# QKV projection and head attention: host-packed weight tiles, reordered tokens, and a new slab layout for qT, kT and vT

A Trainium2 kernel in raw Bass for eight cores, reviewed for correctness before it was run.

## The reference

~~~python
import numpy as np
import jax
import jax.numpy as jnp
def _softmax(x, axis=-1):
    return jax.nn.softmax(x, axis=axis)
def _gelu(x):
    return jax.nn.gelu(x, approximate=True)
def _silu(x):
    return jax.nn.silu(x)
def _sigmoid(x):
    return jax.nn.sigmoid(x)
def _layernorm(x, axis=-1, eps=1e-5):
    m = jnp.mean(x, axis=axis, keepdims=True)
    v = jnp.var(x, axis=axis, keepdims=True)
    return (x - m) / jnp.sqrt(v + eps)
def _scatter_add(tgt, idx, src, axis=0):
    return tgt.at[idx].add(src)
def _segment_sum(src, seg, n):
    return jax.ops.segment_sum(src, seg, n)
kernel_name = 'mk_seq_preln_d1_jaxref_2048_523892'
def setup_inputs(seed: int = 0):
    np.random.seed(seed)
    _w = jnp.asarray
    def _L0_attn_setup():
        import jax, jax.numpy as jnp
        import numpy as np
        DIM = 2048
        N_HEAD = 16
        HEAD_DIM = DIM // N_HEAD
        key = jax.random.key(seed)
        k1, k2, k3 = jax.random.split(key, 3)
        B, N = (8, 4096)
        x = jax.random.normal(k1, (B, N, DIM), dtype=jnp.float32)
        w_qkv = jax.random.normal(k2, (3 * DIM, DIM), dtype=jnp.float32) * DIM ** (-0.5)
        w_proj = jax.random.normal(k3, (DIM, DIM), dtype=jnp.float32) * DIM ** (-0.5)
        return {'x': x, 'w_qkv': w_qkv, 'w_proj': w_proj}
    _L0_attn_in = _L0_attn_setup()
    def _L0_ffn_setup():
        import jax, jax.numpy as jnp
        import numpy as np
        LHS_BITS = 8
        RHS_BITS = 8
        def fake_quant(x, bits, axes):
            qmax = 2.0 ** (bits - 1) - 1.0
            amax = jnp.max(jnp.abs(x), axis=axes, keepdims=True)
            scale = jnp.where(amax > 0, amax / qmax, jnp.ones_like(amax))
            q = jnp.clip(jnp.round(x / scale), -qmax, qmax) * scale
            return x + jax.lax.stop_gradient(q - x)
        key = jax.random.key(seed)
        k1, k2, k3 = jax.random.split(key, 3)
        B, S, D, F = (4, 2048, 2048, 2048)
        x = jax.random.normal(k1, (B, S, D), dtype=jnp.float32)
        kernel = jax.random.normal(k2, (D, F), dtype=jnp.float32) * (1.0 / np.sqrt(D))
        bias = jax.random.normal(k3, (F,), dtype=jnp.float32) * 0.02
        return {'x': x, 'kernel': kernel, 'bias': bias}
    _L0_ffn_in = _L0_ffn_setup()
    _d = {
        "L0_attn_x": _L0_attn_in["x"],
        "L0_attn_w_qkv": _L0_attn_in["w_qkv"],
        "L0_attn_w_proj": _L0_attn_in["w_proj"],
        "L0_ffn_kernel": _L0_ffn_in["kernel"],
        "L0_ffn_bias": _L0_ffn_in["bias"],
    }
    _x0 = _d["L0_attn_x"]
    _d["L0_attn_x"] = jax.random.normal(jax.random.fold_in(jax.random.key(seed), 1), (1, 8192, 2048), dtype=_x0.dtype)
    del _x0
    return _d
def reference(L0_attn_x, L0_attn_w_qkv, L0_attn_w_proj, L0_ffn_kernel, L0_ffn_bias):
    def _L0_attn_ref(x, w_qkv, w_proj):
        import jax, jax.numpy as jnp
        import numpy as np
        DIM = 2048
        N_HEAD = 16
        HEAD_DIM = DIM // N_HEAD
        B, N, D = x.shape
        H, hd = (N_HEAD, HEAD_DIM)
        qkv = (x @ w_qkv.T).reshape(B, N, 3, H, hd)
        q, k, v = (qkv[:, :, 0], qkv[:, :, 1], qkv[:, :, 2])
        scale = hd ** (-0.5)
        att = jnp.einsum('bnid,bnjd->bnij', q, k) * scale
        att = jax.nn.softmax(att, axis=-1)
        out = jnp.einsum('bnij,bnjd->bnid', att, v)
        out = out.transpose(0, 2, 1, 3).reshape(B, N, D)
        return out @ w_proj.T
    def _L0_ffn_ref(x, kernel, bias):
        import jax, jax.numpy as jnp
        import numpy as np
        LHS_BITS = 8
        RHS_BITS = 8
        def fake_quant(x, bits, axes):
            qmax = 2.0 ** (bits - 1) - 1.0
            amax = jnp.max(jnp.abs(x), axis=axes, keepdims=True)
            scale = jnp.where(amax > 0, amax / qmax, jnp.ones_like(amax))
            q = jnp.clip(jnp.round(x / scale), -qmax, qmax) * scale
            return x + jax.lax.stop_gradient(q - x)
        bq = fake_quant(bias, RHS_BITS, -1)
        xq = fake_quant(x, LHS_BITS, -1)
        kq = fake_quant(kernel, RHS_BITS, 0)
        y = jnp.einsum('bsd,df->bsf', xq, kq)
        y = y + bq[None, None, :]
        y = jax.nn.relu(y)
        return fake_quant(y, LHS_BITS, -1)
    x = L0_attn_x
    x = x + _L0_attn_ref(_layernorm(x, axis=-1), L0_attn_w_qkv, L0_attn_w_proj)
    x = x + _L0_ffn_ref(_layernorm(x, axis=-1), L0_ffn_kernel, L0_ffn_bias)
    return x
~~~

## The kernel before

This version passed the check below.

Parts that the change does not touch are left out, as marked.

~~~python
import numpy as np
import ml_dtypes
import concourse.bass as bass
import concourse.mybir as mybir
from concourse.bass_utils import run_bass_kernel_spmd
BF = ml_dtypes.bfloat16
F32 = mybir.dt.float32
BF16 = mybir.dt.bfloat16
I32 = mybir.dt.int32
AF = mybir.ActivationFunctionType
ALU = mybir.AluOpType
AX = mybir.AxisListType
NL, D, H, HD, E = 1024, 2048, 16, 128, 6144
NT, NC, NE, NG = 8, 16, 48, 32
SCALE = float(HD) ** -0.5
EPS = 1e-5
GUARD = 1e-30
Q = 1.0 / 127.0
MAGIC = 12582912.0
INV_D = 1.0 / D
PHASES = 5
def build_program():
    nc = bass.Bass("TRN2", target_bir_lowering=False)
    d_xatt = nc.dram_tensor("x_att", [NL, D], F32, kind="ExternalInput").ap()
    d_xres = nc.dram_tensor("x_res", [NL, D], F32, kind="ExternalInput").ap()
    d_wqkvT = nc.dram_tensor("wqkvT", [D, E], F32, kind="ExternalInput").ap()
    d_wpT = nc.dram_tensor("wpT", [D, D], F32, kind="ExternalInput").ap()
    d_wkT = nc.dram_tensor("wkT", [D, D], F32, kind="ExternalInput").ap()
    d_bias = nc.dram_tensor("bias", [1, D], F32, kind="ExternalInput").ap()
    d_ident = nc.dram_tensor("ident", [128, 128], BF16, kind="ExternalInput").ap()
    d_mask = nc.dram_tensor("mask", [128, 512], BF16, kind="ExternalInput").ap()
    d_out = nc.dram_tensor("out", [NL, D], F32, kind="ExternalOutput").ap()
    BASE = 16640
    def A(name, shape, dt, offset):
        return nc.alloc_sbuf_tensor_at(name, shape, dt, offset=BASE + offset)
    aT = A("aT", [128, 16384], BF16, offset=0)
    xr = A("xr", [128, 16384], F32, offset=0)
    qT = A("qT", [128, 16384], BF16, offset=65536)
    kT = A("kT", [128, 16384], BF16, offset=98304)
    vT = A("vT", [128, 16384], BF16, offset=131072)
    xbuf = [A(f"xbuf{i}", [128, 2048], F32, offset=65536 + 8192 * i) for i in range(2)]
    abuf = [A(f"abuf{i}", [128, 2048], BF16, offset=81920 + 4096 * i) for i in range(2)]
    junkA = A("junkA", [128, 2048], F32, offset=90112)
    qk = A("qk", [128, 32768], BF16, offset=65536)
    wpb = A("wpb", [128, 16384], BF16, offset=131072)
    xqs = [A(f"xqs{i}", [128, 2048], BF16, offset=131072 + 4096 * i) for i in range(2)]
    itile = A("itile", [128, 2048], I32, offset=139264)
    bqi = A("bqi", [128, 2048], I32, offset=139264)
    junkG2 = A("junkG2", [128, 2048], F32, offset=147456)
    ttile = A("ttile", [128, 2048], F32, offset=155648)
    bias_b = A("bias_b", [128, 2048], F32, offset=155648)
    sT = A("sT", [128, 16384], BF16, offset=163840)
    xu2 = A("xu2", [128, 2048], F32, offset=163840)
    xi32 = A("xi32", [128, 2048], I32, offset=172032)
    qx = A("qx", [128, 2048], BF16, offset=180224)
    bqb = A("bqb", [128, 2048], F32, offset=184320)
    wqb = [A(f"wqb{i}", [128, 2048], BF16, offset=198240 + 4096 * i) for i in range(3)]
    Ebuf = [A(f"Ebuf{i}", [128, 512], BF16, offset=0 + 1024 * i) for i in range(2)]
    Embuf = [A(f"Embuf{i}", [128, 512], BF16, offset=2048 + 1024 * i) for i in range(2)]
    Abuf = [A(f"Abuf{i}", [128, 512], BF16, offset=4096 + 1024 * i) for i in range(2)]
    aTTbuf = [A(f"aTTbuf{i}", [128, 512], BF16, offset=6144 + 1024 * i) for i in range(2)]
    V8buf = [A(f"V8buf{i}", [128, 512], BF16, offset=8192 + 1024 * i) for i in range(2)]
    ktb = [A(f"ktb{i}", [128, 1024], F32, offset=198240 + 4096 * i) for i in range(2)]
    ktc = [A(f"ktc{i}", [128, 1024], F32, offset=32768 + 4096 * i) for i in range(2)]
    kti = [A(f"kti{i}", [128, 1024], I32, offset=198240 + 4096 * i) for i in range(2)]
    kqb = [A(f"kqb{i}", [128, 1024], BF16, offset=206432 + 2048 * i) for i in range(3)]
    ident = A("ident", [128, 128], BF16, offset=196608)
    mask4 = A("mask4", [128, 512], BF16, offset=196864)
    cols = A("cols", [128, 88], F32, offset=197888)
    bnbuf = A("bnbuf", [128, 24], F32, offset=212608)
    mn0buf = A("mn0buf", [128, 8], F32, offset=212576)
    def C_S4(p):
        return cols[:, 32 + 4 * p:36 + 4 * p]
    def C_R4(p):
        return cols[:, 40 + 4 * p:44 + 4 * p]
    pF = [nc.alloc_psum_tensor(f"pF{i}", [128, 512], F32) for i in range(4)]
    pH = [nc.alloc_psum_tensor(f"pH{i}", [128, 512], BF16) for i in range(4)]
    sems, cnt = {}, {}
    def S_(name):
        if name not in sems:
            sems[name] = nc.semaphore(name).__enter__()
            cnt[name] = 0
        return sems[name]
    def inc(instr, name, k=1):
        h = S_(name)
        instr.then_inc(h, k)
        cnt[name] += k
        return (name, cnt[name])
    def wt(eng, handle):
        eng.wait_ge(S_(handle[0]), handle[1])
    def col(i):
        return cols[:, i:i + 1]
    def ecopy(eng, dst, srcap):
        if hasattr(eng, "tensor_copy"):
            return eng.tensor_copy(dst, srcap)
        return eng.copy(dst, srcap)
    h_sk = {}
    with nc.Block() as blk:
        def _bEvac(eng, nb, semname, extra=None):
            for e in range(NE):
                if extra is not None and 8 <= e < 40:
                    extra(eng, e - 8)
                eng.wait_ge(S_("bMM"), e + 1)
                sec, head = e // 16, e % 16
                dstT = (qT, kT, vT)[sec]
                dst = dstT.rearrange("p (m b t i) -> p i b t m",
                                     m=16, b=8, t=8, i=16)[
                    :, head, 4 * nb:4 * nb + 4, :, :]
                src = pF[2 * (e % 2) + nb][:, :].rearrange(
                    "p (b t m) -> p b t m", b=4, t=8, m=16)
                inc(ecopy(eng, dst, src), semname)
        def _p1unit(v, i):
            ft, hh = i // 2, i % 2
            v.wait_ge(S_(f"fKt1{i % 2}"), 16 * (i // 2 + 1))
            h1 = inc(v.reduce_max(col(84 + hh), ktc[i % 2][:, :], AX.X,
                                  apply_absolute_value=True), "fK1")
            if hh == 1:
                wt(v, h1)
                h_cb = inc(v.tensor_tensor(col(84), col(84), col(85),
                                           ALU.max), "selfV")
                wt(v, h_cb)
                h_s = inc(v.tensor_scalar(cols[:, 48 + ft:49 + ft],
                                          col(84), Q, GUARD, ALU.mult,
                                          ALU.max), "selfV")
                wt(v, h_s)
                h_sk[ft] = inc(v.reciprocal(cols[:, 64 + ft:65 + ft],
                                            cols[:, 48 + ft:49 + ft]),
                               "selfV")
        @blk.sync
        def _(sync):
            for t in range(NT):
                if t == 2:
                    inc(sync.dma_start(ident[:, :], d_ident[:, :]), "aCn", 16)
                    inc(sync.dma_start(mask4[:, :], d_mask[:, :]), "aCn", 16)
                if t >= 2:
                    sync.wait_ge(S_("aVn"), t - 1)
                    sync.wait_ge(S_("aVv"), t - 1)
                inc(sync.dma_start(xbuf[t % 2][:, :],
                                   d_xatt[128 * t:128 * (t + 1), :]),
                    f"aLd{t % 2}", 16)
            for idx in range(2 * NC):
                ft, hh = idx // 2, idx % 2
                if idx >= 2:
                    sync.wait_ge(S_("fK1"), idx - 1)
                inc(sync.dma_start(ktc[idx % 2][:, :],
                                   d_wkT[128 * ft:128 * (ft + 1),
                                         1024 * hh:1024 * (hh + 1)]),
                    f"fKt1{idx % 2}", 16)
        def _aEvac(s, t):
            for bb in range(4):
                bq = 4 * t + bb
                s.wait_ge(S_("aTt"), bq + 1)
                dst = aT.rearrange("p (c n) -> p c n", c=NC)[
                    :, 4 * bb:4 * bb + 4, 128 * t:128 * (t + 1)]
                src = pH[bq % 4][:, :].rearrange("p (c n) -> p c n", c=4)
                inc(ecopy(s, dst, src), "aEv")
        @blk.scalar
        def _(s):
            for t in range(NT):
                b = 16 * (t % 2)
                s.wait_ge(S_("aVv"), t + 1)
                h_ln = inc(s.activation(col(b + 2), col(b + 4), AF.Ln), "selfS")
                wt(s, h_ln)
                h_rs = inc(s.activation(col(b + 5), col(b + 2), AF.Exp,
                                        scale=-0.5), "aSr")
                wt(s, h_rs)
                h_b1 = inc(s.mul(col(b + 6), col(b + 3), col(b + 5)), "selfS")
                wt(s, h_b1)
                h_b2 = inc(s.activation(col(b + 6), col(b + 6), AF.Identity,
                                        scale=-1.0), "selfS")
                wt(s, h_b2)
                if t >= 2:
                    s.wait_ge(S_("aTt"), 4 * t - 4)
                inc(s.activation(abuf[t % 2][:, :], xbuf[t % 2][:, :], AF.Identity,
                                 bias=col(b + 6), scale=col(b + 5)), "aVn")
                if t >= 1:
                    _aEvac(s, t - 1)
            _aEvac(s, NT - 1)
            _bEvac(s, 1, "bEvS")
        @blk.vector
        def _(v):
            for t in range(NT):
                v.wait_ge(S_(f"aLd{t % 2}"), 16 * (t // 2 + 1))
                b = 16 * (t % 2)
                xbt = xbuf[t % 2]
                h_bn = None
                for q4 in range(4):
                    h_bn = inc(v.bn_stats(bnbuf[:, 6 * q4:6 * q4 + 6],
                                          xbt[:, 512 * q4:512 * (q4 + 1)]),
                               "selfV")
                wt(v, h_bn)
                mv = bnbuf[:, 0:24].rearrange("p (g c) -> p c g", g=8, c=3)
                h_sm = inc(v.reduce_sum(col(b + 3), mv[:, 1, :], AX.X), "selfV")
                h_sq = inc(v.tensor_tensor(cols[:, 80:88], mv[:, 1, :],
                                           mv[:, 1, :], ALU.mult), "selfV")
                h_sv = inc(v.reduce_sum(col(b + 2), mv[:, 2, :], AX.X), "selfV")
                wt(v, h_sq)
                h_s2 = inc(v.reduce_sum(col(b + 4), cols[:, 80:88], AX.X),
                           "selfV")
                wt(v, h_sv)
                h_cv = inc(v.tensor_scalar(col(b + 2), col(b + 2), 1.0 / 2048,
                                           EPS, ALU.mult, ALU.add), "selfV")
                wt(v, h_s2)
                wt(v, h_cv)
                h_ex = inc(v.scalar_tensor_tensor(col(b + 4), col(b + 4), 0.125,
                                                  col(b + 2), ALU.mult, ALU.add),
                           "selfV")
                wt(v, h_sm)
                h_m = inc(v.tensor_scalar(col(b + 3), col(b + 3), 0.125, None,
                                          ALU.mult), "selfV")
                wt(v, h_m)
                h_m2 = inc(v.tensor_tensor(col(b + 2), col(b + 3), col(b + 3),
                                           ALU.mult), "selfV")
                wt(v, h_m2)
                wt(v, h_ex)
                inc(v.tensor_tensor(col(b + 4), col(b + 4), col(b + 2),
                                    ALU.subtract), "aVv")
            inc(v.memset(col(80), -12.0), "aC12")
            _bEvac(v, 0, "bEvV", _p1unit)
        @blk.tensor
        def _(tn):
            def _bHalf(e, nb, bank):
                tn.wait_ge(S_(f"bWq{e % 3}"), 16 * (e // 3 + 1))
                for c in range(NC):
                    wch = wqb[e % 3][:, 128 * c:128 * (c + 1)]
                    mm = tn.matmul(pF[bank][:, :], wch,
                                   aT[:, 1024 * c + 512 * nb:
                                      1024 * c + 512 * (nb + 1)],
                                   start=(c == 0), stop=(c == NC - 1))
                return mm
            tn.wait_ge(S_("aCn"), 32)
            for t in range(NT):
                tn.wait_ge(S_("aVn"), t + 1)
                for bb in range(4):
                    bq = 4 * t + bb
                    if bq >= 4:
                        tn.wait_ge(S_("aEv"), bq - 3)
                    for j in range(4):
                        c = 4 * bb + j
                        tr = tn.transpose(pH[bq % 4][:, 128 * j:128 * (j + 1)],
                                          abuf[t % 2][:, 128 * c:128 * (c + 1)],
                                          ident[:, :])
                    inc(tr, "aTt")
                if t == 5:
                    tn.wait_ge(S_("aEv"), 16)
                    _bHalf(0, 0, 0)
                    _bHalf(1, 0, 2)
            tn.wait_ge(S_("aEv"), 32)
            for e in range(2):
                mm = _bHalf(e, 1, 2 * e + 1)
                inc(mm, "bMM")
            for e in range(2, NE):
                tn.wait_ge(S_(f"bWq{e % 3}"), 16 * (e // 3 + 1))
                tn.wait_ge(S_("bEvV"), e - 1)
                tn.wait_ge(S_("bEvS"), e - 1)
                pa, pb = pF[2 * (e % 2)], pF[2 * (e % 2) + 1]
                for c in range(NC):
                    wch = wqb[e % 3][:, 128 * c:128 * (c + 1)]
                    st, sp = (c == 0), (c == NC - 1)
                    tn.matmul(pa[:, :], wch, aT[:, 1024 * c:1024 * c + 512],
                              start=st, stop=sp)
                    mm = tn.matmul(pb[:, :], wch,
                                   aT[:, 1024 * c + 512:1024 * c + 1024],
                                   start=st, stop=sp)
                inc(mm, "bMM")
        @blk.gpsimd
        def _(g):
            for e in range(NE):
                if e >= 3:
                    g.wait_ge(S_("bMM"), e - 2)
                src = d_wqkvT[:, 128 * e:128 * (e + 1)].rearrange(
                    "(c p) e -> p c e", p=128)
                dst = wqb[e % 3][:, :].rearrange("p (c e) -> p c e", c=NC)
                inc(g.dma_start(dst, src), f"bWq{e % 3}", 16)
    if PHASES >= 3:
     def slab(m, b):
        return 128 * (8 * m + b)
     with nc.Block() as blk:
        @blk.tensor
        def _(tn):
            for g in range(NG + 1):
                if g < NG:
                    m, cg = g // 2, g % 2
                    if g >= 2:
                        tn.wait_ge(S_("cV8e"), g - 1)
                    for j in range(4):
                        sl = slab(m, 4 * cg + j)
                        tr = tn.transpose(pH[2 + g % 2][:, 128 * j:128 * (j + 1)],
                                          vT[:, sl:sl + 128], ident[:, :])
                    inc(tr, "cV8t")
                    if g >= 2:
                        tn.wait_ge(S_("cExp"), g - 1)
                    for j in range(4):
                        sl = slab(m, 4 * cg + j)
                        mm = tn.matmul(pF[g % 2][:, 128 * j:128 * (j + 1)],
                                       qT[:, sl:sl + 128], kT[:, sl:sl + 128],
                                       start=True, stop=True)
                    inc(mm, "cA8")
                k = g - 1
                if k >= 0:
                    tn.wait_ge(S_("cAsc"), k + 1)
                    if k >= 2:
                        tn.wait_ge(S_("cT1e"), k - 1)
                    for j in range(4):
                        tr = tn.transpose(pH[k % 2][:, 128 * j:128 * (j + 1)],
                                          Abuf[k % 2][:, 128 * j:128 * (j + 1)],
                                          ident[:, :])
                    inc(tr, "cAtT")
                    tn.wait_ge(S_("cT1e"), k + 1)
                    tn.wait_ge(S_("cV8e"), k + 1)
                    if k >= 2:
                        tn.wait_ge(S_("cO8e"), k - 1)
                    for j in range(4):
                        mm = tn.matmul(pF[2 + k % 2][:, 128 * j:128 * (j + 1)],
                                       V8buf[k % 2][:, 128 * j:128 * (j + 1)],
                                       aTTbuf[k % 2][:, 128 * j:128 * (j + 1)],
                                       start=True, stop=True)
                    inc(mm, "cO8")
        @blk.scalar
        def _(s):
            s.wait_ge(S_("aC12"), 1)
            for g in range(NG + 1):
                if g < NG:
                    s.wait_ge(S_("cA8"), g + 1)
                    if g >= 2:
                        s.wait_ge(S_("cAsc"), g - 1)
                    inc(s.activation(Ebuf[g % 2][:, :], pF[g % 2][:, :], AF.Exp,
                                     bias=col(80), scale=SCALE), "cExp")
                k = g - 1
                if k >= 0:
                    s.wait_ge(S_("cAtT"), k + 1)
                    if k >= 2:
                        s.wait_ge(S_("cO8"), k - 1)
                    inc(s.copy(aTTbuf[k % 2][:, :], pH[k % 2][:, :]), "cT1e")
                    s.wait_ge(S_("cO8"), k + 1)
                    km, kc = k // 2, k % 2
                    dst = sT.rearrange("p (t x) -> p t x", t=8)[
                        :, 4 * kc:4 * kc + 4, 128 * km:128 * (km + 1)]
                    inc(s.copy(
                        dst, pF[2 + k % 2][:, :].rearrange("p (j l) -> p j l", j=4)),
                        "cO8e")
        @blk.vector
        def _(v):
            for g in range(NG + 1):
                if g < NG:
                    p = g % 2
                    v.wait_ge(S_("cV8t"), g + 1)
                    if g >= 2:
                        v.wait_ge(S_("cO8"), g - 1)
                    inc(v.tensor_copy(V8buf[g % 2][:, :], pH[2 + g % 2][:, :]),
                        "cV8e")
                    v.wait_ge(S_("cExp"), g + 1)
                    h_mask = inc(v.tensor_tensor(Embuf[p][:, :], Ebuf[p][:, :],
                                                 mask4[:, :], ALU.mult), "selfV")
                    wt(v, h_mask)
                    h_rs = inc(v.reduce_sum(
                        C_S4(p), Embuf[p][:, :].rearrange("p (b n) -> p b n", b=4),
                        AX.X), "selfV")
                    wt(v, h_rs)
                    h_rc = inc(v.reciprocal(C_R4(p), C_S4(p)), "selfV")
                    if g >= 2:
                        v.wait_ge(S_("cAtT"), g - 1)
                    wt(v, h_rc)
                    for j in range(4):
                        instr = v.tensor_scalar(Abuf[p][:, 128 * j:128 * (j + 1)],
                                                Embuf[p][:, 128 * j:128 * (j + 1)],
                                                C_R4(p)[:, j:j + 1], None, ALU.mult)
                        if j < 3:
                            inc(instr, "selfV")
                    inc(instr, "cAsc")
        @blk.gpsimd
        def _(g):
            for m in range(NC):
                g.wait_ge(S_("cV8t"), 2 * m + 2)
                if m >= 4:
                    g.wait_ge(S_(f"dWp{m % 4}"), 16 * (m // 4))
                src = d_wpT[128 * m:128 * (m + 1), 0:1024]
                inc(g.dma_start(wpb[:, 1024 * m:1024 * (m + 1)], src),
                    f"dWp{m % 4}", 16)
            for m in range(NC):
                g.wait_ge(S_("dMM"), 8)
                if m >= 4:
                    g.wait_ge(S_(f"dWp{m % 4}"), 64 + 16 * (m // 4))
                src = d_wpT[128 * m:128 * (m + 1), 1024:2048]
                inc(g.dma_start(wpb[:, 1024 * m:1024 * (m + 1)], src),
                    f"dWp{m % 4}", 16)
            for k in range(NT - 1):
# ... lines 388 to 398 left out
        def _(sync):
            _xq = {2: 0, 3: 0, 4: 1, 5: 1, 6: 2, 7: 2, 0: 3, 1: 3}
            for t in (2, 3, 4, 5, 6, 7, 0, 1):
# ... lines 402 to 405 left out
                inc(sync.dma_start(xr[:, 2048 * t:2048 * (t + 1)],
                                   d_xres[128 * t:128 * (t + 1), :]),
                    f"dXr{t % 2}", 16)
            for idx in range(2 * NC):
                ft, hh = idx // 2, idx % 2
                sync.wait_ge(S_("fK1"), 2 * NC)
                if idx >= 2:
                    sync.wait_ge(S_("fKv"), idx - 1)
# ... lines 414 to 433 left out
        def _(tn):
# ... lines 435 to 448 left out
            for h in range(2):
                for Mt in range(NT):
# ... lines 451 to 453 left out
                    if Mt == 1:
                        for ln in range(4):
                            tn.wait_ge(S_(f"dWp{ln}"), 64 * (h + 1))
                    for m in range(NC):
                        if Mt == 0:
                            tn.wait_ge(S_(f"dWp{m % 4}"),
                                       64 * h + 16 * (m // 4 + 1))
                        st, sp = (m == 0), (m == NC - 1)
                        lhs = sT[:, 2048 * Mt + 128 * m:2048 * Mt + 128 * (m + 1)]
                        tn.matmul(pF[2 * (idx % 2)][:, :], lhs,
# ... lines 464 to 484 left out
            for Mt in range(NT):
# ... lines 486 to 488 left out
                for u in range(4):
                    if Mt >= 1:
                        if u < 2:
                            tn.wait_ge(S_("gP1"), 2 * (Mt - 1) + u + 1)
                        else:
                            tn.wait_ge(S_("gP1V"), 2 * (Mt - 1) + u - 1)
                    for c in range(NC):
                        if u == 0 and c % 4 == 0:
                            tn.wait_ge(S_("gXq"), 4 * Mt + c // 4 + 1)
                        mm = tn.matmul(
                            pF[u][:, :],
                            xqs[Mt % 2][:, 128 * c:128 * (c + 1)],
                            qk[:, 2048 * c + 512 * u:2048 * c + 512 * (u + 1)],
                            start=(c == 0), stop=(c == NC - 1))
                    inc(mm, "gMM")
                    if u == 1 and Mt + 1 < NT:
                        _gTp(Mt + 1)
        hs0 = {}
        def _dEvac(v, idx):
# ... lines 508 to 510 left out
            v.wait_ge(S_(f"dXr{Mt % 2}"), 16 * _xpos)
            h_ev = None
            for uu in range(2):
                c0 = 2048 * Mt + 512 * (2 * h + uu)
# ... lines 515 to 525 left out
        def _eStats1(v, Mt):
# ... lines 527 to 542 left out
            h_mn = inc(v.tensor_tensor(cols[:, 56 + Mt:57 + Mt],
                                       mn0buf[:, Mt:Mt + 1], col(b + 6),
                                       ALU.min), "selfV")
            h_bn = None
            for q4 in range(4):
                h_bn = inc(v.bn_stats(bnbuf[:, 6 * q4:6 * q4 + 6],
# ... lines 549 to 567 left out
            h_m = inc(v.tensor_scalar(cols[:, 32 + Mt:33 + Mt],
                                      cols[:, 32 + Mt:33 + Mt], 0.125, None,
                                      ALU.mult), "selfV")
            wt(v, h_m)
# ... lines 572 to 576 left out
            inc(v.tensor_tensor(col(b + 4), col(b + 4), col(b + 2),
                                ALU.subtract), "gVv")
            return (h_mx, h_mn)
        @blk.vector
        def _(v):
# ... lines 582 to 587 left out
            def _gXiC(t):
# ... lines 589 to 592 left out
                wt(v, hmag[t])
                inc(v.tensor_scalar(xi32[:, :], xu2[:, :], MAGIC, None,
                                    ALU.subtract), "gXi")
            def _part2(t):
# ... lines 597 to 627 left out
                inc(v.scalar_tensor_tensor(cols[:, 32 + t:33 + t],
                                           cols[:, 32 + t:33 + t], -1.0,
                                           cols[:, 40 + t:41 + t], ALU.mult,
                                           ALU.mult), "gVb")
            for i in range(2 * NC):
                ft = i // 2
                if i >= 4 and i % 2 == 0:
# ... lines 635 to 643 left out
                h_kv = inc(v.tensor_scalar(kti[i % 2][:, :], ktb[i % 2][:, :],
                                           MAGIC, None, ALU.subtract), "fKv")
                if i >= 3:
                    v.wait_ge(S_("fFt"), 2 * i - 4)
# ... lines 648 to 656 left out
            for Mt in range(NT + 2):
                if Mt < NT:
# ... lines 659 to 663 left out
                    if Mt == 0:
# ... lines 665 to 680 left out
                        wt(v, h4)
                        h5 = inc(v.tensor_scalar(bqi[:, :], junkG2[:, :], MAGIC, None,
                                                 ALU.subtract), "selfV")
                        wt(v, h5)
                        inc(v.tensor_scalar(bqb[:, :], bqi[:, :], col(82), None, ALU.mult),
                            "gBq")
                k = Mt - 2
                if k == NT - 1:
# ... lines 689 to 695 left out
                    for u in range(2, 4):
                        v.wait_ge(S_("gMM"), 4 * k + u + 1)
                        inc(v.tensor_scalar(ttile[:, 512 * u:512 * (u + 1)],
                                            pF[u][:, :], cols[:, 48 + k:49 + k],
                                            None, ALU.mult), "gP1V")
                    v.wait_ge(S_("gP1V"), 2 * k + 2)
                    h_y1 = inc(v.tensor_tensor(ttile[:, 1024:2048],
# ... lines 703 to 724 left out
                    for hh2 in range(2):
# ... lines 726 to 731 left out
                        h_yi = inc(v.tensor_scalar(itile[:, cs],
                                                   junkG2[:, cs], MAGIC,
                                                   None, ALU.subtract),
                                   "selfV")
                        wt(v, h_yi)
# ... lines 737 to 739 left out
                elif k >= 0:
                    b = 16 * (k % 2)
                    for u in range(2, 4):
                        v.wait_ge(S_("gMM"), 4 * k + u + 1)
                        inc(v.tensor_scalar(ttile[:, 512 * u:512 * (u + 1)],
                                            pF[u][:, :], cols[:, 48 + k:49 + k],
                                            None, ALU.mult), "gP1V")
                    v.wait_ge(S_("gP1"), 2 * k + 2)
                    v.wait_ge(S_("gP1V"), 2 * k + 2)
# ... lines 749 to 766 left out
                    h_z = inc(v.tensor_scalar(junkG2[:, :], ttile[:, :],
                                              cols[:, 64 + k:65 + k], MAGIC,
                                              ALU.mult, ALU.add), "gVz")
                    wt(v, h_z)
                    h_yi = inc(v.tensor_scalar(itile[:, :], junkG2[:, :],
                                               MAGIC, None, ALU.subtract),
                               "selfV")
                    wt(v, h_yi)
                    inc(v.tensor_scalar(junkG2[:, :], itile[:, :],
                                        cols[:, 56 + k:57 + k], 0.0,
                                        ALU.mult, ALU.max), "gV1")
        def _sLnexp(s, Mt):
            b = 16 * (Mt % 2)
            s.wait_ge(S_("gVv"), Mt + 1)
            h_ln = inc(s.activation(col(b + 2), col(b + 4), AF.Ln), "selfS")
            wt(s, h_ln)
            inc(s.activation(cols[:, 40 + Mt:41 + Mt], col(b + 2), AF.Exp,
                             scale=-0.5), "gSr")
        @blk.scalar
        def _(s):
            def _u2(t):
                s.wait_ge(S_("gVb"), t + 1)
                if t == 0:
                    s.wait_ge(S_("dMM"), 10)
                else:
                    s.wait_ge(S_("gXi"), t)
                inc(s.activation(xu2[:, :], xr[:, 2048 * t:2048 * (t + 1)],
                                 AF.Identity, bias=cols[:, 32 + t:33 + t],
                                 scale=cols[:, 40 + t:41 + t]), "gU2")
            def _gGx(t):
                s.wait_ge(S_("gXi"), t + 1)
                if t >= 1:
                    s.wait_ge(S_("gTp"), 4 * t)
                else:
                    s.wait_ge(S_("dMM"), 13)
                inc(s.copy(qx[:, :], xi32[:, :]), "gGx")
            for fidx in range(2 * NC):
                ft, hh = fidx // 2, fidx % 2
                for b2 in range(2):
                    slot = (2 * fidx + b2) % 4
                    s.wait_ge(S_("fFt"), 2 * fidx + b2 + 1)
                    dst = qk.rearrange("p (c f) -> p c f", c=NC)[
                        :, 8 * hh + 4 * b2:8 * hh + 4 * b2 + 4,
                        128 * ft:128 * (ft + 1)]
                    src = pH[slot][:, :].rearrange("p (c f) -> p c f", c=4)
                    inc(ecopy(s, dst, src), "fFe")
                if fidx == 28:
                    _u2(0)
                if fidx % 2 == 0 and 18 <= fidx <= 28:
                    _sLnexp(s, (fidx - 18) // 2)
            for Mt in range(NT + 1):
                if Mt < NT:
                    _gGx(Mt)
                    if Mt + 1 < NT:
                        _u2(Mt + 1)
                    if Mt in (0, 1):
                        _sLnexp(s, 6 + Mt)
                    if Mt >= 2:
                        s.wait_ge(S_("gMM"), 4 * Mt - 4)
                    for bb in range(4):
                        s.wait_ge(S_("gTp"), 4 * Mt + bb + 1)
                        if Mt == 0 and bb == 0:
                            s.wait_ge(S_("dMM"), 16)
                        inc(s.copy(xqs[Mt % 2][:, 512 * bb:512 * (bb + 1)],
                                   pH[bb][:, :]), "gXq")
                k = Mt - 1
                if k >= 0:
                    if k == 0:
                        s.wait_ge(S_("gBq"), 1)
                    else:
                        s.wait_ge(S_("gVz"), k)
                    for u in range(2):
                        s.wait_ge(S_("gMM"), 4 * k + u + 1)
                        inc(s.activation(ttile[:, 512 * u:512 * (u + 1)],
                                         pF[u][:, :], AF.Copy,
                                         scale=cols[:, 48 + k:49 + k]), "gP1")
    if PHASES < 4:
        with nc.Block() as blk:
            @blk.sync
            def _(sync):
                for Mt in range(NT):
                    inc(sync.dma_start(d_out[128 * Mt:128 * (Mt + 1), :],
                                       xr[:, 2048 * Mt:2048 * (Mt + 1)]),
                        "zOut", 16)
                sync.wait_ge(S_("zOut"), 16 * NT)
    return nc
_CACHE = {}
def _host_inputs(L0_attn_x, L0_attn_w_qkv, L0_attn_w_proj, L0_ffn_kernel,
                 L0_ffn_bias):
    x = np.ascontiguousarray(np.asarray(L0_attn_x, dtype=np.float32)[0])
    WqkvT = np.ascontiguousarray(np.asarray(L0_attn_w_qkv, dtype=np.float32).T)
    WpT = np.ascontiguousarray(np.asarray(L0_attn_w_proj, dtype=np.float32).T)
    WkT = np.ascontiguousarray(np.asarray(L0_ffn_kernel, dtype=np.float32).T)
    biasr = np.ascontiguousarray(
        np.asarray(L0_ffn_bias, dtype=np.float32).reshape(1, D))
    ident = np.eye(128, dtype=np.float32).astype(BF)
    m = np.zeros((128, 128), dtype=np.float32)
    for t in range(8):
        m[t * 16:(t + 1) * 16, t * 16:(t + 1) * 16] = 1.0
    mask4 = np.ascontiguousarray(np.tile(m, (1, 4))).astype(BF)
    g = np.arange(64)
    h = np.arange(16)
    in_maps, rows_all = [], []
    for k in range(8):
        rows = (h[None, :] * 512 + 64 * k + g[:, None]).reshape(-1)
        rows_all.append(rows)
        in_maps.append({
            "x_att": np.ascontiguousarray(x[1024 * k:1024 * (k + 1)]),
            "x_res": np.ascontiguousarray(x[rows]),
            "wqkvT": WqkvT, "wpT": WpT, "wkT": WkT, "bias": biasr,
            "ident": ident, "mask": mask4,
        })
    return in_maps, rows_all
def kernel(L0_attn_x, L0_attn_w_qkv, L0_attn_w_proj, L0_ffn_kernel, L0_ffn_bias):
    in_maps, rows_all = _host_inputs(L0_attn_x, L0_attn_w_qkv, L0_attn_w_proj,
                                     L0_ffn_kernel, L0_ffn_bias)
    key = PHASES
    if key not in _CACHE:
        _CACHE[key] = build_program()
    res = run_bass_kernel_spmd(_CACHE[key], in_maps, core_ids=list(range(8)))
    out = np.empty((1, 8192, 2048), dtype=np.float32)
    for k in range(8):
        out[0, rows_all[k]] = res.results[k]["out"]
    return out
~~~

## The change

The change makes the QKV weight loads and the projection's PSUM evacuations contiguous. The host packs `wqkvT` so that each of the 48 weight tiles is a plain 128 x 2048 block. It also permutes the tokens within a core, so that `_bEvac` copies runs of eight neighbouring elements into `qT`, `kT` and `vT` instead of a scattered four-level pattern. The slab index, the attention mask and the output row list are rewritten to match the new order, so the attention and projection that follow compute the same result.

~~~diff
--- before.py
+++ after.py
@@ -22,9 +22,9 @@
 def build_program():
     nc = bass.Bass("TRN2", target_bir_lowering=False)
     d_xatt = nc.dram_tensor("x_att", [NL, D], F32, kind="ExternalInput").ap()
     d_xres = nc.dram_tensor("x_res", [NL, D], F32, kind="ExternalInput").ap()
-    d_wqkvT = nc.dram_tensor("wqkvT", [D, E], F32, kind="ExternalInput").ap()
+    d_wqkvT = nc.dram_tensor("wqkvT", [128 * NE, D], F32, kind="ExternalInput").ap()
     d_wpT = nc.dram_tensor("wpT", [D, D], F32, kind="ExternalInput").ap()
     d_wkT = nc.dram_tensor("wkT", [D, D], F32, kind="ExternalInput").ap()
     d_bias = nc.dram_tensor("bias", [1, D], F32, kind="ExternalInput").ap()
     d_ident = nc.dram_tensor("ident", [128, 128], BF16, kind="ExternalInput").ap()
@@ -102,13 +102,13 @@
                     extra(eng, e - 8)
                 eng.wait_ge(S_("bMM"), e + 1)
                 sec, head = e // 16, e % 16
                 dstT = (qT, kT, vT)[sec]
-                dst = dstT.rearrange("p (m b t i) -> p i b t m",
-                                     m=16, b=8, t=8, i=16)[
-                    :, head, 4 * nb:4 * nb + 4, :, :]
+                dst = dstT.rearrange("p (x i t) -> p i x t",
+                                     x=128, i=16, t=8)[
+                    :, head, 64 * nb:64 * nb + 64, :]
                 src = pF[2 * (e % 2) + nb][:, :].rearrange(
-                    "p (b t m) -> p b t m", b=4, t=8, m=16)
+                    "p (x t) -> p x t", x=64, t=8)
                 inc(ecopy(eng, dst, src), semname)
         def _p1unit(v, i):
             ft, hh = i // 2, i % 2
             v.wait_ge(S_(f"fKt1{i % 2}"), 16 * (i // 2 + 1))
@@ -267,15 +267,14 @@
         def _(g):
             for e in range(NE):
                 if e >= 3:
                     g.wait_ge(S_("bMM"), e - 2)
-                src = d_wqkvT[:, 128 * e:128 * (e + 1)].rearrange(
-                    "(c p) e -> p c e", p=128)
-                dst = wqb[e % 3][:, :].rearrange("p (c e) -> p c e", c=NC)
-                inc(g.dma_start(dst, src), f"bWq{e % 3}", 16)
+                inc(g.dma_start(wqb[e % 3][:, :],
+                                d_wqkvT[128 * e:128 * (e + 1), :]),
+                    f"bWq{e % 3}", 16)
     if PHASES >= 3:
      def slab(m, b):
-        return 128 * (8 * m + b)
+        return 128 * (16 * b + m)
      with nc.Block() as blk:
         @blk.tensor
         def _(tn):
             for g in range(NG + 1):
@@ -853,26 +852,31 @@
 _CACHE = {}
 def _host_inputs(L0_attn_x, L0_attn_w_qkv, L0_attn_w_proj, L0_ffn_kernel,
                  L0_ffn_bias):
     x = np.ascontiguousarray(np.asarray(L0_attn_x, dtype=np.float32)[0])
-    WqkvT = np.ascontiguousarray(np.asarray(L0_attn_w_qkv, dtype=np.float32).T)
+    Wqkv = np.asarray(L0_attn_w_qkv, dtype=np.float32)
+    WqkvT = np.ascontiguousarray(
+        Wqkv.reshape(NE, 128, NC, 128).transpose(0, 3, 2, 1)).reshape(128 * NE, D)
     WpT = np.ascontiguousarray(np.asarray(L0_attn_w_proj, dtype=np.float32).T)
     WkT = np.ascontiguousarray(np.asarray(L0_ffn_kernel, dtype=np.float32).T)
     biasr = np.ascontiguousarray(
         np.asarray(L0_ffn_bias, dtype=np.float32).reshape(1, D))
     ident = np.eye(128, dtype=np.float32).astype(BF)
     m = np.zeros((128, 128), dtype=np.float32)
     for t in range(8):
-        m[t * 16:(t + 1) * 16, t * 16:(t + 1) * 16] = 1.0
+        m[t::8, t::8] = 1.0
     mask4 = np.ascontiguousarray(np.tile(m, (1, 4))).astype(BF)
-    g = np.arange(64)
-    h = np.arange(16)
+    a8 = np.arange(8)
+    a16 = np.arange(16)
+    toks = (128 * a8[:, None, None] + a16[None, :, None]
+            + 16 * a8[None, None, :]).reshape(-1)
     in_maps, rows_all = [], []
     for k in range(8):
-        rows = (h[None, :] * 512 + 64 * k + g[:, None]).reshape(-1)
+        rows = (a16[None, :, None] * 512 + 64 * k + 8 * a8[:, None, None]
+                + a8[None, None, :]).reshape(-1)
         rows_all.append(rows)
         in_maps.append({
-            "x_att": np.ascontiguousarray(x[1024 * k:1024 * (k + 1)]),
+            "x_att": np.ascontiguousarray(x[1024 * k + toks]),
             "x_res": np.ascontiguousarray(x[rows]),
             "wqkvT": WqkvT, "wpT": WpT, "wkT": WkT, "bias": biasr,
             "ident": ident, "mask": mask4,
         })
~~~

## The check

The check is the build for the chip, then a run in the instruction-level simulator with its race detector on. The run must end, and the outputs must be finite and agree with the reference within bounds. The ways it can end:

A. it passes
B. a data race: two accesses to the same memory (SBUF, PSUM or DRAM) that nothing orders, a PSUM bank conflict among them
C. a semaphore race: a wait that different increments can meet, or an increment or clear that is not ordered with a wait and can change what the wait sees
D. deadlock or hang: instructions wait on each other for ever, whether the build finds the cycle, the simulator stops, or the run times out
E. NaN or inf turns up in an output or on the way
F. wrong values: finite, but they differ from the reference by more than the check allows
G. a read of memory that was never written or still holds another tile's data, or an access out of bounds
H. the build refuses the kernel: no space, an operand or instruction that the hardware rules do not allow, or a check of the builder such as low-precision accumulation
I. the chip stops the program with an error

## The review, before the run

**Weight packing: safe.** `reshape(NE, 128, NC, 128).transpose(0, 3, 2, 1)` puts weight row 128e+e', input 128c+p at row 128e+p, column 128c+e'. The old DMA built the same tile in `wqb`. The load still casts fp32 to bf16 on the gpsimd queue, which supports casting. Its `bMM` wait and its 16 counts per `bWq` slot are unchanged.

**Token order: safe.** Position 128b+8m+t holds token 128b+16t+m. In `_bEvac`, x = 16b+m, and the destination column is 128x+8i+t. `slab` returns `128 * (16 * b + m)`, which agrees. Source and destination are both [128, 64, 8].

**Mask and rows: safe.** Within a slab the index is l = 8i+t, so equal t means equal l mod 8, which is `m[t::8, t::8]`. `sT` keeps 2048b+128m+l. Output row 128b+8i+t maps to 512i+64k+8b+t, as the reference's head-major reshape requires. `x_res` uses the same rows.

**Evacuation hazards: safe.** Vector writes columns 0..8191 of each tensor and scalar writes 8192..16383, so they are disjoint. `qT` lies over `xbuf` and `abuf`. The first evacuation waits on `bMM`, which follows `aEv` 32 and therefore all of the layernorm phase. The PE still waits on `bEvV` and `bEvS` before it reuses banks.

**Attention PSUM banks and semaphores: safe.** The cV8t, cV8e, cExp, cAsc, cT1e and cO8 counts do not depend on slab addresses.

**Least trust: `vT` against `wpb`.** Both are [128, 16384] bf16 at offset 131072, so they are the same bytes. The gpsimd stream prefetches the projection weights into `vT` while attention runs:

- `g.wait_ge(S_("cV8t"), 2 * m + 2)`
- `g.dma_start(wpb[:, 1024 * m:1024 * (m + 1)], src)`

This recycling depended on the old layout. `slab(m, b) = 128 * (8 * m + b)` placed all eight slabs of group m in columns 1024m..1024m+1023. Two transpose groups (g = 2m and 2m+1) consumed exactly that block, so `cV8t >= 2m+2` proved it dead.

Under the new layout those two groups read slabs 16b+m, which are spread over the tensor at a stride of 2048 columns. The change leaves the DMA loop as it was.

- Chunk m = 0 writes columns 0..1023, which are slabs x = 0..7, meaning b = 0 and token groups 0..7.
- At `cV8t` = 2 only token group 0 has been transposed.
- Slab (1, 0), columns 128..255, is read by the PE at g = 2. Slab (7, 0) is read at g = 14.
- Chunk 1 writes slabs 8..15 (b = 0, groups 8..15) after `cV8t` = 4. None of those eight has been read.

In general, chunk m covers b = m//2 and groups m' from 8(m%2) to 8(m%2)+7. A slab is protected only when m' <= m. Over all sixteen chunks, 60 of the 128 slabs lack protection.

Nothing else orders these accesses. Inside the attention loop the PE waits on `cV8e`, `cExp`, `cAsc`, `cT1e` and `cO8e`. It waits on `dWp` only later, in the projection. The `dWp` waits in the DMA loop only pace that queue against itself.

The PE's `tn.transpose(..., vT[:, sl:sl + 128], ident[:, :])` at g >= 2 is therefore unordered with the DMA write to the same bytes. A race detector that works on addresses should report it early in attention. Without one, projection weights would be transposed as V and the output would be finite but wrong.

`qT` and `kT` have no such early reuse in the visible attention code. `qk` covers them, but the scalar writes it only after its attention loop.

Chances: A 3%, B 87%, C 1%, D 1%, E 1%, F 5%, G 1%, H 1%, I 0%.

Forecast: B

## The result

The version failed with a data race.

~~~text
RaceCondition: Single-core race (core 0)
READ(vT_47) without proper synchronization with prior op WRITE(wpb_54) that updates dWp0 to 16, but this READ only waited on dWp0 >= 0. The prior op is SDMA packets on SWDGE queue 0 (qPoolDynamic) engines 0,1,2,3,4,5,6,7,8,9,10,11,12,13,14,15 (#48 on engine 0).
Prior Instruction I-4297 :  PL DMACopy out=[dt.bfloat16@wpb_54_set:[[16384, 128], [1, 1024]]] in=[dt.float32@wpT_set:[[2048, 128], [1, 1024]]] queue=qPoolDynamic mode=Copy oob_is_err=True cce_op=AluOpType.bypass single_packet=False ant_dge_precooked=False  update:S[dWp0]+=16
Current Instruction I-2861 :  PE Matmult out=[dt.bfloat16@pH2_set:[[512, 128], [1, 128]]] in=[dt.bfloat16@ident_89_set:[[128, 128], [1, 128]], dt.bfloat16@vT_47_set+128:[[16384, 128], [1, 128]]] start_tensor_calc=True stop_tensor_calc=True is_transpose=True tile_size=(128, 128) tile_position=(0, 0) 
~~~

## The repair

A later version passed the same check. Against the failing version:

~~~diff
--- before.py
+++ after.py
@@ -266,37 +266,34 @@
         @blk.gpsimd
         def _(g):
             for e in range(NE):
                 if e >= 3:
                     g.wait_ge(S_("bMM"), e - 2)
                 inc(g.dma_start(wqb[e % 3][:, :],
                                 d_wqkvT[128 * e:128 * (e + 1), :]),
                     f"bWq{e % 3}", 16)
     if PHASES >= 3:
-     def slab(m, b):
-        return 128 * (16 * b + m)
      with nc.Block() as blk:
         @blk.tensor
         def _(tn):
             for g in range(NG + 1):
                 if g < NG:
-                    m, cg = g // 2, g % 2
                     if g >= 2:
                         tn.wait_ge(S_("cV8e"), g - 1)
                     for j in range(4):
-                        sl = slab(m, 4 * cg + j)
+                        sl = 512 * g + 128 * j
                         tr = tn.transpose(pH[2 + g % 2][:, 128 * j:128 * (j + 1)],
                                           vT[:, sl:sl + 128], ident[:, :])
                     inc(tr, "cV8t")
                     if g >= 2:
                         tn.wait_ge(S_("cExp"), g - 1)
                     for j in range(4):
-                        sl = slab(m, 4 * cg + j)
+                        sl = 512 * g + 128 * j
                         mm = tn.matmul(pF[g % 2][:, 128 * j:128 * (j + 1)],
                                        qT[:, sl:sl + 128], kT[:, sl:sl + 128],
                                        start=True, stop=True)
                     inc(mm, "cA8")
                 k = g - 1
                 if k >= 0:
                     tn.wait_ge(S_("cAsc"), k + 1)
                     if k >= 2:
                         tn.wait_ge(S_("cT1e"), k - 1)
@@ -326,24 +323,20 @@
                     inc(s.activation(Ebuf[g % 2][:, :], pF[g % 2][:, :], AF.Exp,
                                      bias=col(80), scale=SCALE), "cExp")
                 k = g - 1
                 if k >= 0:
                     s.wait_ge(S_("cAtT"), k + 1)
                     if k >= 2:
                         s.wait_ge(S_("cO8"), k - 1)
                     inc(s.copy(aTTbuf[k % 2][:, :], pH[k % 2][:, :]), "cT1e")
                     s.wait_ge(S_("cO8"), k + 1)
-                    km, kc = k // 2, k % 2
-                    dst = sT.rearrange("p (t x) -> p t x", t=8)[
-                        :, 4 * kc:4 * kc + 4, 128 * km:128 * (km + 1)]
-                    inc(s.copy(
-                        dst, pF[2 + k % 2][:, :].rearrange("p (j l) -> p j l", j=4)),
-                        "cO8e")
+                    inc(s.copy(sT[:, 512 * k:512 * (k + 1)],
+                               pF[2 + k % 2][:, :]), "cO8e")
         @blk.vector
         def _(v):
             for g in range(NG + 1):
                 if g < NG:
                     p = g % 2
                     v.wait_ge(S_("cV8t"), g + 1)
                     if g >= 2:
                         v.wait_ge(S_("cO8"), g - 1)
                     inc(v.tensor_copy(V8buf[g % 2][:, :], pH[2 + g % 2][:, :]),
~~~

## Which parts matter

Each of these was run through the same check:

- only the part of the repair at lines 286 to 286 (from `sl = slab(m, 4 * cg + j)`) of the failing version: gave wrong values ("output 0 (1, 8192, 2048): relative error 5.669e-01 (under 2e-2 is asked for); farthest at (0, 1045, 833): -2.9636831283569336 for 3.4667649269104004")
- only the part of the repair at lines 293 to 293 (from `sl = slab(m, 4 * cg + j)`) of the failing version: failed with a data race, as before
- only the part of the repair at lines 335 to 340 (from `km, kc = k // 2, k % 2`) of the failing version: failed with a data race, as before
- the repair without its part at lines 275 to 276 (from `def slab(m, b):`) of the failing version: passed the check
- the repair without its part at lines 282 to 282 (from `m, cg = g // 2, g % 2`) of the failing version: passed the check
- the repair without its part at lines 335 to 340 (from `km, kc = k // 2, k % 2`) of the failing version: gave wrong values ("output 0 (1, 8192, 2048): relative error 5.673e-01 (under 2e-2 is asked for); farthest at (0, 2183, 1575): -3.723660945892334 for 2.060201406478882")

## Why

**The fault.** `vT` and `wpb` are both [128, 16384] bf16 tiles at offset 131072, so they are the same bytes. During attention the gpsimd stream loads projection weights over `vT`. Against the PE's reads, each load is gated only by `g.wait_ge(S_("cV8t"), 2 * m + 2)` and writes `wpb[:, 1024 * m:1024 * (m + 1)]`.

That wait says that transpose groups 0 to 2m+1 are finished. It protects chunk m only if those groups have read every column of it. Under the old `slab`, `128 * (8 * m + b)`, groups 2m and 2m+1 read exactly columns 1024m to 1024m+1023. The change made it `return 128 * (16 * b + m)`. The same two groups now read eight slabs at a stride of 2048 columns, while the load still overwrites a contiguous 1024.

**How the message arises.**
- The prior write starts at `wpb_54_set` with no offset, has 1024 columns and brings dWp0 to 16. That is the first load, m = 0, on columns 0 to 1023, released at `cV8t` = 2.
- The current read is `vT_47_set+128`. The equation 128 * (16b + m) = 128 has only the solution b = 0, m = 1, which is group g = 2 with j = 0. The output `pH2_set` with no offset agrees.
- In PE code order, the increment that brings `cV8t` to 2 comes at the end of the g = 1 transposes, before this read. The load may therefore start before the read.
- The PE does not wait on `dWp` inside its attention loop, hence "this READ only waited on dWp0 >= 0".

**What the repair does.** It walks the slabs linearly with `sl = 512 * g + 128 * j`. Groups 2m and 2m+1 again read columns 1024m to 1024m+1023, so the unchanged wait is once more proof that the chunk is dead. This cures the race; no wait was added or loosened.

The single-part runs divide the work:
- **Line 286, the `vT` read.** Alone it brought the check past the race and on to wrong values (5.669e-01). This line removes the race. The values are wrong because V now belongs to one slab while q and k still belong to another.
- **Line 293, the `qT` and `kT` read.** Alone it left the race, since the `vT` addresses were unchanged. Its job is to put q and k on the same slab as V.
- **Lines 335 to 340, the `sT` destination.** Alone they left the race. Leaving them out of the repair gave wrong values (5.673e-01). With x = 16b + m, the place 2048b + 128m in `sT` equals 128x. Group k, holding x = 4k to 4k+3, therefore belongs at `sT[:, 512 * k:512 * (k + 1)]`.
- **Lines 275 to 276 and line 282.** The repair passes without either part. They only remove code that is no longer used.

Lines 286, 293 and 335 to 340 thus work as one change: one stops the race, and the other two carry the new slab order through to the output.

**Not settled.** The repair without line 293 alone was not run. Keeping the strided slabs and delaying the loads until all 32 transpose groups are finished should also remove the race, at the cost of overlap (not run). The tool reported one conflict. By the address arithmetic many later slabs were exposed too, but no run lists them.

## On a chip

It would be a real hazard on a chip: the gpsimd DMA and the PE share these bytes with no semaphore that orders the load after the exposed reads, and a load that lands first makes the PE transpose projection weights as V, giving finite wrong values with nothing in the code to flag it. This rests on the code and on the Trainium skill's page "Trainium Architecture — The Big Picture", which says that engines run independently and that unsynchronised access to the same memory is a real hazard. No chip run is shown, so how often the load wins is unknown.

## The review in hindsight

The forecast was right, in both letter and place. The deciding step was to follow a semaphore the diff does not touch: the review noticed that `vT` and `wpb` share offset 131072. It then asked what `cV8t >= 2m+2` proves once slabs sit 2048 columns apart.

It named slab (1, 0), columns 128..255, read at g = 2, as exposed to chunk 0. The tool reported exactly that read against that write. The count of 60 unprotected slabs out of 128 also holds when redone chunk by chunk.

The layout, mask and row mapping that it called safe fit the repair's pass, since the repair leaves those lines as they are. No real flaw shows.

## What to carry to other kernels

When a change reorders how a buffer is walked, look for every other tile that overlaps its bytes and ask what each wait on its reader's counter now proves. A count of finished groups protects a range of bytes only while no later group reads any of that range; an untouched wait can become wrong because the addresses behind it moved. When the walk order is then repaired, carry the new order through every operand and into the destination: here the `vT` line alone ended the race but gave wrong values.
